# A change to a kernel

A Trainium2 kernel in raw Bass. Each change is traced through the code before it is run; then its result is given, and at the end why.

## The inputs

The reference program's inputs, by name, type and shape:

~~~text
x: float32 [1354, 256]
adj: float32 [1354, 1354]
L0_gnn_W_sa: float32 [256, 256]
L0_gnn_a_sa: float32 [1, 512]
L0_gnn_W_gcnb: float32 [256, 256]
L0_gnn_b_gcnb: float32 [256]
L0_gnn_Wa: float32 [1, 512]
L0_gnn_ba: float32 [1]
L0_gnn_Wb: float32 [1, 512]
L0_gnn_bb: float32 [1]
L0_ffn_gate_w: float32 [256, 16]
L0_ffn_routing_bias: float32 [16]
L0_ffn_w1: float32 [16, 256, 1365]
L0_ffn_w2: float32 [16, 256, 1365]
L0_ffn_w3: float32 [16, 1365, 256]
L0_ffn_sw1: float32 [256, 1365]
L0_ffn_sw2: float32 [256, 1365]
L0_ffn_sw3: float32 [1365, 256]
~~~

## The kernel

This version passes the check below. Parts that the changes do not touch are left out, as marked.

~~~python
from contextlib import ExitStack
import concourse.bass as bass
from concourse import mybir
F32 = mybir.dt.float32
F32R = mybir.dt.float32r
U32 = mybir.dt.uint32
I32 = mybir.dt.int32
ALU = mybir.AluOpType
ACT = mybir.ActivationFunctionType
AX = mybir.AxisListType
P = 128
EPS = 1e-5
ATTN_EPS = 1e-5
TOPK = 4
def cdiv(a, b):
    return -(-a // b)
def hidden_chunks(hidden):
    return [min(P, cdiv(hidden, 8) * 8 - c) for c in range(0, hidden, P)]
def graph_attention_and_routed_experts(nc, x, adjT, w_sa, w_saT, w_gcn, a_cols, attn_cols,
                                       attn_bias, gcn_bias, gate_w, routing_bias, w_ffn, hidden, out):
    NTOK, D = out.shape
    NT = x.shape[0] // P
    NPAD = NT * P
    LAST = NTOK - (NT - 1) * P
    KD = D // P
    NE = gate_w.shape[1]
    NEXP = NE + 1
    CHUNKS = hidden_chunks(hidden)
    NC = len(CHUNKS)
    PIECES = [2 * KD * w + D for w in CHUNKS]
    WCOLS = sum(PIECES)
    AT = [sum(PIECES[:j]) for j in range(NC)]
    LOW_DVE = list(range(0, NC, 4))
    LOW_POOL = [j for j in range(NC) if j % 4]
    EVEN, ODD = (NC + 1) // 2, NC // 2
    WIDE = 3
    SHARED = [WIDE] * (NT // WIDE) + ([NT % WIDE] if NT % WIDE else [])
    NSH = len(SHARED)
    BLOCK = WIDE * P
    DIGIT = 4
    PER_WORD = 24 // DIGIT
    WORDS = cdiv(NE, PER_WORD)
    LAG = 2
    MAX_ROUTED = TOPK * NTOK // P + 2 * NE
    XS_TILES = MAX_ROUTED + WIDE
    MAXB = NT
    PW = D + 1 + NE
    STAGE = 4
    GROUPS = [(0, 6), (6, 9), (9, NT)]
    GROUP_ENDS = [b - 1 for _, b in GROUPS]
    ROUTE = {7: (0, 1), 8: (2, 3), 9: (4, 5)}
    MID, LATE = (tuple(range(*g)) for g in GROUPS[1:])
    def before(j, ring):
        return max(c for c in range(NC) if c % ring == j % ring)
    xs = nc.dram_tensor("expert_inputs", [XS_TILES * P, PW], F32, kind="Internal").ap()
    sums = nc.dram_tensor("token_sums", [NPAD + P, D], F32, kind="Internal").ap()
    with ExitStack() as ctx:
        def sem(name):
            return ctx.enter_context(nc.semaphore(name))
        def sb(name, shape, dt=F32):
            return ctx.enter_context(nc.sbuf_tensor(name, shape, dt))
# ... lines 62 to 106 left out
        def gsb(name, shape, dt=F32):
            return graph.enter_context(nc.sbuf_tensor(name, shape, dt))
# ... lines 109 to 121 left out
        def rsb(name, shape, dt=F32):
            return rows.enter_context(nc.sbuf_tensor(name, shape, dt))
# ... lines 124 to 127 left out
        cwl = rsb("cwl", [P, KD, 2 * D], F32R)
        cv = rsb("cv", [P, KD, 6])
        wsT = rsb("wsT", [P, KD, D])
        ac = rsb("ac", [P, KD, 2])
# ... lines 132 to 136 left out
        def esb(name, shape, dt=F32):
            return experts.enter_context(nc.sbuf_tensor(name, shape, dt))
        WH, WL = [esb("w_high0", [P, WCOLS], F32R)], [esb("w_low0", [P, WCOLS], F32R)]
        stage = [esb(f"stage{i}", [P, max(PIECES)]) for i in range(STAGE)]
        WH += [esb("w_high1", [P, WCOLS], F32R)]
        WL += [esb("w_low1", [P, WCOLS], F32R)]
# ... lines 143 to 154 left out
        ps = [ctx.enter_context(nc.psum_tensor(f"bank{i}", [P, 512], F32)) for i in range(8)]
        A_BANK, B_BANK, Y_BANK, X_BANK = (0, 2), (1, 3), (4, 5, 6), 7
# ... lines 157 to 160 left out
        var_ready, std_ready = sem("var_ready"), sem("std_ready")
        xn1_ready, xnT_psum, xnTh_ready, xnT_ready = (
            sem("xn1_ready"), sem("xnT_psum"), sem("xnTh_ready"), sem("xnT_ready"))
        u_psum, u_ready, cwh_ready, cw_ready = sem("u_psum"), sem("u_ready"), sem("cwh_ready"), sem("cw_ready")
        node_psum, node_act, node_dve = sem("node_psum"), sem("node_act"), sem("node_dve")
        srep_ready, srow_psum, srow_ready = sem("srep_ready"), sem("srow_psum"), sem("srow_ready")
# ... lines 167 to 171 left out
        gate_psum, gate_read, chosen_ready, pos_psum = (
            sem("gate_psum"), sem("gate_read"), sem("chosen_ready"), sem("pos_psum"))
        counts_ready, slots_ready = sem("counts_ready"), sem("slots_ready")
        gshift, gexp_ready = sem("gshift"), sem("gexp_ready")
        adj_free = sem("adj_free")
        rows_filled = sem("rows_filled")
        stage_in = [sem(f"stage_in{i}") for i in range(STAGE)]
        high_dve, high_act, low_dve, low_pool = sem("high_dve"), sem("high_act"), sem("low_dve"), sem("low_pool")
        x_loaded, xT_psum, xTf_ready, xTh_ready, xT_ready = (
            sem("x_loaded"), sem("xT_psum"), sem("xTf_ready"), sem("xTh_ready"), sem("xT_ready"))
        gate_done, up_done, silu_done, h_done = sem("gate_done"), sem("up_done"), sem("silu_done"), sem("h_done")
        hh_ready, hl_ready, down_done = sem("hh_ready"), sem("hl_ready"), sem("down_done")
        meta_read, meta_ready, pos_read = sem("meta_read"), sem("meta_ready"), sem("pos_read")
        y_taken, y_stored, out_stored = sem("y_taken"), sem("y_stored"), sem("out_stored")
        rows_moved = sem("rows_moved")
        SCATTERS = NT * TOPK
        FILLS = [(r, min(4, XS_TILES - r)) for r in range(0, XS_TILES, 4)]
        def norm_bank(t):
            if t in LATE:
                return X_BANK, (t - LATE[0]) * KD * P, NT
            if t in MID:
                q = t - MID[0] + 1
                return 3 + q // 2, q % 2 * KD * P, LATE[0]
            return 3 + t % 2, 0, t + 1
        def gate_bank(t):
            if t in LATE:
                return X_BANK, (t - LATE[0]) * NE, NT
            if t in MID:
                return 5, (t - MID[0]) * NE, LATE[0]
            return 5 + t % 2, 0, t + 1
        def low_wait(eng, e, j):
            done, mine = (low_pool, LOW_POOL) if j % 4 else (low_dve, LOW_DVE)
            eng.wait_ge(done, e * len(mine) + (mine.index(j) + 1))
        def low_wait_before(eng, e, j):
            done, mine = (low_pool, LOW_POOL) if j % 4 else (low_dve, LOW_DVE)
            eng.wait_ge(done, (e - 1) * len(mine) + (mine.index(j) + 1))
        def high_wait(eng, e, j):
            if j % 2:
                eng.wait_ge(high_act, e * ODD + (j // 2 + 1))
            else:
                eng.wait_ge(high_dve, e * EVEN + (j // 2 + 1))
        def stage_wait(eng, e, j):
            uses = len(range(j % STAGE, NC, STAGE))
            eng.wait_ge(stage_in[j % STAGE], e * (16 * uses) + 16 * (j // STAGE + 1))
        def piece(buf, j):
            return buf[:, AT[j]:AT[j] + PIECES[j]]
        def raw(j):
            return stage[j % STAGE][:, 0:PIECES[j]]
        SPLIT_AT = {0: (0, 1), **{c: (c + 1,) for c in range(1, NC - 4)}, NC - 4: (NC - 3, NC - 2), NC - 3: (NC - 1,)}
        TAKE_X = (5, 7)
        X_PARTS = [(0, NT // 2), (NT // 2, NT)]
        TAKE_X_FIRST = (7, 9)
        def pieces_at(c, prep):
            return () if prep is None else SPLIT_AT.get(c, ())
        def load_words(eng, name):
            word = [eng.alloc_register(f"{name}_word{i}") for i in range(WORDS)]
            for i, w in enumerate(word):
                eng.reg_load(w, words_i[0:1, i:i + 1])
            regs = (word, *(eng.alloc_register(f"{name}_{what}") for what in ("odd", "more", "more_now")))
            take_digit(eng, regs)
            return regs
        def take_digit(eng, regs):
            word, odd_next, more_next, more_now = regs
            whole = (1 << (DIGIT * PER_WORD)) - 1
            lowest = eng.snap(word[0], min_val=0, max_val=whole)
            eng.reg_mov(odd_next, lowest & 1)
            eng.reg_mov(more_next, (lowest >> 1) & ((1 << (DIGIT - 1)) - 1))
            for i, w in enumerate(word):
                eng.reg_alu(w, w, DIGIT, ALU.logical_shift_right)
                if i + 1 < WORDS:
                    after = eng.snap(word[i + 1], min_val=0, max_val=whole)
                    eng.reg_add(w, w, (after & ((1 << DIGIT) - 1)) << (DIGIT * (PER_WORD - 1)))
        def go_on(eng, regs):
            _, _, more_next, more_now = regs
            eng.reg_mov(more_now, more_next)
            take_digit(eng, regs)
        def is_odd(eng, regs):
            return eng.snap(regs[1], min_val=0, max_val=1) > 0
        def blocks_more(eng, regs):
            return eng.snap(regs[3], min_val=0, max_val=MAXB // 2)
        block = ctx.enter_context(nc.Block())
        @block.sync
        def _(sp):
# ... lines 255 to 259 left out
            sp.dma_start(ac[:, :, :], a_cols.rearrange("(k p) n -> p k n", p=P)).then_inc(par_in, 16)
            sp.dma_start(cv[:, :, 0:4], attn_cols.rearrange("(k p) n -> p k n", p=P)).then_inc(par_in, 16)
            sp.dma_start(gatew[:, :, :], gate_w.rearrange("(k p) n -> p k n", p=P)).then_inc(par_in, 16)
            sp.dma_start(adj_sb[:, :, :], adjT.rearrange("(n p) i -> p n i", p=P)).then_inc(adj_in, 16)
# ... lines 264 to 267 left out
            for r, n in FILLS:
                sp.dma_start(xs[r * P:(r + n) * P, :].rearrange("(q p) d -> p q d", p=P),
                             fill[:, :].unsqueeze(1).to_broadcast([P, n, PW])).then_inc(rows_filled, 16)
            sp.dma_start(sums[NPAD:NPAD + P, :], fill[:, 0:D]).then_inc(y_stored, 16)
            sp.wait_ge(rows_filled, 16 * len(FILLS))
            sp.wait_ge(y_stored, 16)
            sp.wait_ge(adj_free, 1)
            def load_expert(e):
                for j in range(NC):
                    if j >= STAGE:
                        low_wait(sp, e, j - STAGE)
                    elif not (isinstance(e, int) and e == 0):
                        low_wait_before(sp, e, before(j, STAGE))
                    src = w_ffn[e, :, AT[j]:AT[j] + PIECES[j]] if isinstance(e, int) else \
                        w_ffn[bass.ds(e, 1), :, AT[j]:AT[j] + PIECES[j]].rearrange("e p n -> (e p) n")
                    sp.dma_start(raw(j), src).then_inc(stage_in[j % STAGE], 16)
            load_expert(0)
            load_expert(1)
            with sp.Fori(2, NEXP) as e:
                load_expert(e)
            sp.wait_ge(counts_ready, 1)
            total = sp.value_load(total_i[0:1, 0:1], min_val=NT + NE, max_val=NT + MAX_ROUTED)
            all_added = sp.alloc_register("all_added")
# ... lines 291 to 297 left out
        def _(pool):
# ... lines 299 to 324 left out
            def split_low(e, p, j):
                high_wait(pool, e, j)
                pool.tensor_tensor(piece(WL[p], j), raw(j), piece(WH[p], j).bitcast(F32),
                                   ALU.subtract).then_inc(low_pool, 1)
            for j in LOW_POOL:
                split_low(0, 0, j)
            pool.wait_ge(slots_ready, 1)
            pool.wait_ge(rows_filled, 16 * len(FILLS))
            for n in range(NT):
                r = LAST if n == NT - 1 else P
                for k in range(TOPK):
                    pool.indirect_dma_start(
                        out=xs[:, :], out_offset=bass.IndirectOffsetOnAxis(ap=slot_i[0:r, k, n:n + 1], axis=0),
                        in_=xn[0:r, n, :], in_offset=None).then_inc(rows_moved, 16)
            for j in LOW_POOL:
                split_low(1, 1, j)
            tile_no = pool.alloc_register("pool_tile")
            pool.reg_mov(tile_no, NT + 1)
            added = pool.alloc_register("rows_added")
            pool.reg_mov(added, 16 * SCATTERS)
            def add_rows(size):
                for t in range(size):
                    pool.wait_ge(y_taken, pool.snap(tile_no, min_val=NT + 1, max_val=NT + MAX_ROUTED))
                    pool.reg_add(tile_no, tile_no, 1)
                    pool.wait_ge(rows_moved, added)
                    pool.reg_add(added, added, 16)
                    pool.indirect_dma_start(
                        out=sums[:, :], out_offset=bass.IndirectOffsetOnAxis(ap=dest[:, t:t + 1], axis=0),
                        in_=ysb[:, t, :], in_offset=None, compute_op=ALU.add).then_inc(rows_moved, 16)
            def expert(e, p):
                if p is not None:
                    for j in LOW_POOL:
                        split_low(e + 1, p, j)
                first_odd = is_odd(pool, regs)
                go_on(pool, regs)
                with pool.If(first_odd):
                    add_rows(WIDE)
                with pool.Else():
                    add_rows(2)
                more = blocks_more(pool, regs)
                with pool.If(more > 0):
                    with pool.Fori(0, more):
                        add_rows(2)
                with pool.Else():
                    pass
            regs = load_words(pool, "pool")
            with pool.Fori(0, (NE - 2) // 2) as q:
                expert(q * 2 + 1, 0)
# ... lines 373 to 376 left out
        def _(act):
# ... lines 378 to 386 left out
            def take_srow(b):
                c, w = b * 512, min(512, NPAD - b * 512)
                act.wait_ge(srow_psum, cdiv(c + w, P))
                act.activation(srow[:, c:c + w], ps[b][:, 0:w], ACT.Copy).then_inc(srow_ready, 1)
            for n in range(NT):
                act.wait_ge(node_psum, n + 1)
                act.activation(node[:, n, 0:D], ps[3 + n % 2][:, 0:D], ACT.Copy)
                act.activation(node_adj[:, n, 0:D], ps[3 + n % 2][:, D:2 * D], ACT.Copy).then_inc(node_act, 1)
                if n >= 5 and n % 4 == 1:
                    take_srow(n // 4 - 1)
            take_srow(2)
            act.wait_ge(srow_ready, 3)
            act.wait_ge(node_dve, NT)
            def score(n):
                act.activation(e_sb[:, n, :], srow[:, :], ACT.Identity, bias=scol[:, n, 3:4]).then_inc(score_v, 1)
# ... lines 402 to 409 left out
            def split_high(e, p, j):
                stage_wait(act, e, j)
                act.activation(piece(WH[p], j), raw(j), ACT.Copy).then_inc(high_act, 1)
            def take_xT(g, half):
                act.wait_ge(xT_psum, g * 2 + (half + 1))
                if half == 0:
                    act.activation(xTf[:, :, 0:2 * P], ps[X_BANK][:, :].rearrange("p (k t) -> p k t", k=KD),
                                   ACT.Copy).then_inc(xTf_ready, 1)
                else:
                    act.activation(xTf[:, :, 2 * P:BLOCK], ps[X_BANK][:, 0:KD * P].rearrange("p (k t) -> p k t", k=KD),
                                   ACT.Copy).then_inc(xTf_ready, 1)
            def high_xT(k):
                act.activation(xTh[:, k, :], xTf[:, k, :], ACT.Copy).then_inc(xTh_ready, 1)
            act.wait_ge(att_sum, 1)
            act.activation(att[:, :, :], att[:, :, :], ACT.Sigmoid).then_inc(att_ready, 1)
            for n in range(NT):
# ... lines 426 to 429 left out
                if n == NT - 1:
                    take_xT(0, 0)
                    take_xT(0, 1)
                    act.wait_ge(xTf_ready, 2)
                    for k in range(KD):
                        high_xT(k)
# ... lines 436 to 440 left out
            def load_rows(t):
                act.dma_start(xg[:, :, :], xs[bass.ds((t - NT) * P, BLOCK), :].rearrange("(q p) d -> p q d", p=P))\
                    .then_inc(x_loaded, 16)
            def store_own(g):
                act.wait_ge(y_taken, sum(SHARED[:g + 1]))
                first_row, size = sum(SHARED[:g]) * P, SHARED[g]
                act.dma_start(sums[first_row:first_row + size * P, :].rearrange("(q p) d -> p q d", p=P),
                              ysb[:, 0:size, :]).then_inc(y_stored, 16)
            def compute(g, t, size, prep, first=False, rows_next=True, regs=None):
                if rows_next:
                    act.wait_ge(xT_psum, g * 2 + 2)
                    if not isinstance(g, int):
                        act.wait_ge(meta_read, g + (1 - NSH))
                    load_rows(t + size)
                n = size * P
                def high(c):
                    act.wait_ge(h_done, g * NC + (c + 1))
                    if c >= 2:
                        act.wait_ge(down_done, g * NC + (c - 1))
                    elif not first:
                        act.wait_ge(down_done, g * NC)
                    r = CHUNKS[c]
                    act.activation(hh[0:r, c % 2, 0:n], hid[0:r, c % 2, 0:n], ACT.Copy).then_inc(hh_ready, 1)
                for c in range(NC):
                    if c == 2 and isinstance(g, int) and g:
                        store_own(g - 1)
                    act.wait_ge(gate_done, g * NC + (c + 1))
                    if c >= 2:
                        act.wait_ge(hl_ready, g * NC + (c - 1))
                    elif not first:
                        act.wait_ge(hl_ready, g * NC)
                    r = CHUNKS[c]
                    act.activation(hid[0:r, c % 2, 0:n], ps[A_BANK[c % 2]][0:r, 0:n], ACT.Silu).then_inc(silu_done, 1)
                    if c:
                        high(c - 1)
                    if c == 3 and regs is not None:
                        go_on(act, regs)
                    for j in pieces_at(c, prep):
                        if j % 2:
                            split_high(prep[0], prep[1], j)
                    take_x = TAKE_X_FIRST if first else TAKE_X
                    if first and c == 4:
                        act.wait_ge(gshift, 1)
                        act.activation(top[:, :, 0:TOPK], top[:, :, 0:TOPK], ACT.Exp).then_inc(gexp_ready, 1)
                    if c == take_x[0]:
                        act.wait_ge(xT_ready, g * KD + KD)
                        take_xT(g + 1, 0)
                    if c == take_x[1]:
                        take_xT(g + 1, 1)
                act.wait_ge(up_done, g * NC + NC)
                act.wait_ge(xTf_ready, g * 2 + 4)
                high_xT(0)
                high(NC - 1)
                for k in range(1, KD):
                    high_xT(k)
            for g, size in enumerate(SHARED):
                if g == NSH - 1:
                    act.wait_ge(rows_moved, 16 * SCATTERS)
                compute(g, NT - size, size, (1, 1) if g == NSH - 2 else None, first=g == 0,
                        rows_next=g == NSH - 1)
            store_own(NSH - 1)
            act.wait_ge(counts_ready, 1)
            act.wait_ge(y_stored, 16 * (NSH + 1))
            block_no, tile_no = act.alloc_register("act_block"), act.alloc_register("act_tile")
            act.reg_mov(block_no, NSH)
            act.reg_mov(tile_no, NT)
            def routed(size, prep, regs=None):
                compute(act.snap(block_no, min_val=NSH, max_val=NSH + MAX_ROUTED // 2),
                        act.snap(tile_no, min_val=NT, max_val=NT + MAX_ROUTED - size), size, prep, regs=regs)
                act.reg_add(block_no, block_no, 1)
                act.reg_add(tile_no, tile_no, size)
            def expert(e, nxt):
                with act.If(is_odd(act, regs)):
                    routed(WIDE, nxt, regs)
                with act.Else():
                    routed(2, nxt, regs)
                more = blocks_more(act, regs)
                with act.If(more > 0):
                    with act.Fori(0, more):
                        routed(2, None)
                with act.Else():
                    pass
            regs = load_words(act, "act")
            with act.Fori(0, (NE - 2) // 2) as q:
                expert(q * 2 + 1, (q * 2 + 2, 0))
                expert(q * 2 + 2, (q * 2 + 3, 1))
            expert(NEXP - 2, (NEXP - 1, 0))
            expert(NEXP - 1, None)
        @block.vector
        def _(dve):
            steps = [0]
            def link(ins):
                steps[0] += 1
                ins.then_inc(dve_step, 1)
                dve.wait_ge(dve_step, steps[0])
            for i, (a, b) in enumerate(X_PARTS):
                dve.wait_ge(x_in[i], 16)
# ... lines 538 to 543 left out
            dve.tensor_scalar(rstd[:, :], mv[:, :, 1], EPS, None, ALU.add).then_inc(var_ready, 1)
            dve.wait_ge(std_ready, 1)
            link(dve.reciprocal(rstd[:, :], rstd[:, :]))
            for n in range(NT):
                dve.tensor_scalar(xn[:, n, 0:D], xres[:, n, :], mv[:, n, 0:1], rstd[:, n:n + 1],
                                  ALU.subtract, ALU.mult).then_inc(xn1_ready, 1)
            dve.wait_ge(cwh_ready, 1)
            dve.tensor_tensor(cwl[:, :, :], cw[:, :, :], cwh[:, :, :].bitcast(F32), ALU.subtract).then_inc(cw_ready, 1)
            dve.memset(node[:, :, D:D + 1], 1.0)
            for n in range(NT):
                dve.wait_ge(xnTh_ready, n + 1)
                cols = slice(n * P, (n + 1) * P)
                dve.tensor_tensor(xnTl[:, :, cols], ps[n % 4][:, 0:KD * P].rearrange("p (k t) -> p k t", k=KD),
                                  xnTh[:, :, cols].bitcast(F32), ALU.subtract).then_inc(xnT_ready, 1)
            dve.wait_ge(u_psum, 1)
            dve.tensor_copy(cv[:, :, 4:6], ps[7][:, 0:2 * KD].rearrange("p (k c) -> p k c", k=KD)).then_inc(u_ready, 1)
            for n in range(NT):
                dve.wait_ge(node_psum, n + 1)
                dve.tensor_copy(node_adj[:, n, D:D + 2], ps[5 + n % 2][:, 0:2])
                dve.tensor_copy(scol[:, n, :], ps[5 + n % 2][:, 2:6]).then_inc(node_dve, 1)
                dve.wait_ge(node_dve, n + 1)
                if n >= 2:
                    dve.wait_ge(srow_psum, n - 1)
                dve.tensor_copy(srep[:, n % 2, :], scol[:, n, 2:3].to_broadcast([P, P])).then_inc(srep_ready, 1)
            dve.wait_ge(adj_in, 16)
            def mask(n):
                dve.wait_ge(score_e, n + 1)
                dve.scalar_tensor_tensor(out=e_sb[:, n, :], in0=adj_sb[:, n, :], scalar=0.0, in1=e_sb[:, n, :],
                                         op0=ALU.not_equal, op1=ALU.mult).then_inc(e_ready, 1)
            for n in range(NT):
                dve.wait_ge(score_v, n + 1)
                dve.scalar_tensor_tensor(out=e_sb[:, n, :], in0=e_sb[:, n, :], scalar=0.01, in1=e_sb[:, n, :],
                                         op0=ALU.mult, op1=ALU.max).then_inc(score_w, 1)
                if n:
                    mask(n - 1)
# ... lines 579 to 589 left out
            def mix(n):
                pa = ps[n % 3]
                dve.wait_ge(xa_psum, n + 1)
                link(dve.tensor_scalar(small[:, n, 0:1], pa[:, D:D + 1], ATTN_EPS, None, ALU.add))
                link(dve.reciprocal(small[:, n, 1:2], small[:, n, 0:1]))
                link(dve.tensor_tensor(small[:, n, 2:3], small[:, n, 1:2], att[:, n, 0:1], ALU.mult))
                dve.scalar_tensor_tensor(out=z[:, n % 2, :], in0=pa[:, 0:D], scalar=small[:, n, 2:3],
                                         in1=xb[:, n, 0:D], op0=ALU.mult, op1=ALU.add).then_inc(z_ready, 1)
            def add_graph(n):
                dve.wait_ge(gn_ready, n + 1)
                link(dve.tensor_tensor(xres[:, n, :], xres[:, n, :], z[:, n % 2, :], ALU.add))
                link(dve.bn_stats(stats[:, n, :], xres[:, n, :]))
                link(dve.bn_aggr(mv[:, n, :], stats[:, n, :]))
                last = dve.tensor_scalar(rstd[:, n:n + 1], mv[:, n, 1:2], EPS, None, ALU.add)
                if n in GROUP_ENDS:
                    last.then_inc(var_ready, 1)
            def norm(n):
                firsts = [a for a, _ in GROUPS]
                if n in firsts:
                    q = firsts.index(n)
                    dve.wait_ge(std_ready, 2 + q)
                    part = slice(*GROUPS[q])
                    link(dve.reciprocal(rstd[:, part], rstd[:, part]))
                dve.tensor_scalar(xn[:, n, 0:D], xres[:, n, :], mv[:, n, 0:1], rstd[:, n:n + 1],
                                  ALU.subtract, ALU.mult).then_inc(xn2_ready, 1)
            def take_xT2(n):
                bank, o, count = norm_bank(n)
                dve.wait_ge(xT2_psum, count)
                dve.tensor_copy(xT2[:, n % 3, :, :], ps[bank][:, o:o + KD * P].rearrange("p (k t) -> p k t", k=KD))\
                    .then_inc(xT2_ready, 1)
            def route(n):
                bank, o, count = gate_bank(n)
                dve.wait_ge(gate_psum, count)
                dve.tensor_tensor(gates[:, n, :], ps[bank][:, o:o + NE], rbias[:, :], ALU.add).then_inc(gate_read, 1)
                dve.wait_ge(gate_read, n + 1)
                link(dve.max(top[:, n, :], gates[:, n, :]))
                link(dve.max_index(top_i[:, n, :], top[:, n, :], gates[:, n, :]))
            def low_xT(g, k):
                dve.wait_ge(xTh_ready, g * KD + (k + 1))
                dve.tensor_tensor(xTl[:, k, :], xTf[:, k, :], xTh[:, k, :].bitcast(F32), ALU.subtract)\
                    .then_inc(xT_ready, 1)
            def split(e, p, j):
                if j % 2 == 0:
                    stage_wait(dve, e, j)
                    dve.tensor_copy(piece(WH[p], j), raw(j)).then_inc(high_dve, 1)
                if j % 4 == 0:
                    high_wait(dve, e, j)
                    dve.tensor_tensor(piece(WL[p], j), raw(j), piece(WH[p], j).bitcast(F32), ALU.subtract)\
                        .then_inc(low_dve, 1)
            for i in range(NT - 1):
                mix(i)
                if i:
                    add_graph(i - 1)
                for t in ROUTE.get(i, ()):
                    norm(t)
                for t in ROUTE.get(i - 1, ()):
                    take_xT2(t)
                for t in ROUTE.get(i - 2, ()):
                    route(t)
                if i:
                    split(0, 0, i - 1)
            mix(NT - 1)
            add_graph(NT - 2)
            for j in range(NT - 2, NC):
                split(0, 0, j)
            add_graph(NT - 1)
            for t in ROUTE[NT - 2]:
                take_xT2(t)
            for t in ROUTE[NT - 3]:
                route(t)
            for k in range(KD):
                low_xT(0, k)
            for t in MID:
                norm(t)
            for t in ROUTE[NT - 2]:
                route(t)
            for t in MID:
                take_xT2(t)
            def norm_late():
                for n in LATE:
                    norm(n)
            def take_late():
                for n in MID:
                    route(n)
                for n in LATE:
                    take_xT2(n)
            def choose():
                for n in LATE:
                    route(n)
                dve.wait_ge(numbers, 9 + PER_WORD)
                dve.wait_ge(masks, 3)
# ... lines 681 to 692 left out
            def count_tiles():
                dve.wait_ge(pos_psum, 1)
                each = ps[X_BANK][:, NT * NE:2 * NT * NE].rearrange("p (n e) -> p n e", n=NT)
                for n in range(NT):
                    link(dve.tensor_tensor(base[:, n + 1, :], base[:, n, :], each[:, n, :], ALU.add))
                earlier = ps[X_BANK][:, 0:NT * NE].rearrange("p (n e) -> p n e", n=NT)
                dve.tensor_tensor(slot[:, :, :], earlier, base[:, 0:NT, :], ALU.add).then_inc(pos_read, 1)
                dve.wait_ge(pos_read, 1)
            def count_blocks():
# ... lines 702 to 717 left out
                dve.tensor_copy(words_i[:, :], words[0:1, :])
                dve.tensor_copy(total_i[:, :], total_f[0:1, :]).then_inc(counts_ready, 1)
            def find_slots():
                link(dve.tensor_tensor(slot0[:, :], tiles_to[:, :], ntile[:, :], ALU.subtract))
                link(dve.tensor_scalar(slot0[:, :], slot0[:, :], float(P), None, ALU.mult))
                link(dve.tensor_tensor(slot[:, :, :], slot[:, :, :], slot0[:, :].unsqueeze(1).to_broadcast([P, NT, NE]),
                                       ALU.add))
                link(dve.tensor_tensor(pick[:, :, :, :], onehot[:, :, :, :],
                                       slot[:, :, :].unsqueeze(1).to_broadcast([P, TOPK, NT, NE]), ALU.mult))
                link(dve.tensor_reduce(slot_k[:, :, :], pick[:, :, :, :], AX.X, ALU.add))
                link(dve.tensor_copy(slot_i[:, :, :], slot_k[:, :, :]))
# ... lines 729 to 740 left out
            ROUTING = {0: norm_late, 1: take_late, 2: choose, 4: count_tiles, 5: count_blocks, 6: find_slots, 7: weigh}
            def compute(g, t, size, e, prep, regs=None):
                n = size * P
                if e is not None:
                    dve.tensor_copy(meta[:, :, :], xg[:, :, D:PW]).then_inc(meta_read, 1)
                def low(c):
                    r = CHUNKS[c]
                    dve.wait_ge(hh_ready, g * NC + (c + 1))
                    dve.tensor_tensor(hl[0:r, c % 2, 0:n], hid[0:r, c % 2, 0:n], hh[0:r, c % 2, 0:n].bitcast(F32),
                                      ALU.subtract).then_inc(hl_ready, 1)
                for c in range(NC):
                    r = CHUNKS[c]
                    dve.wait_ge(up_done, g * NC + (c + 1))
                    dve.wait_ge(silu_done, g * NC + (c + 1))
                    dve.tensor_tensor(hid[0:r, c % 2, 0:n], hid[0:r, c % 2, 0:n], ps[B_BANK[c % 2]][0:r, 0:n], ALU.mult)\
                        .then_inc(h_done, 1)
                    if c:
                        low(c - 1)
                    if c == 3 and regs is not None:
                        go_on(dve, regs)
                    for j in pieces_at(c, prep):
                        split(prep[0], prep[1], j)
                    if isinstance(g, int) and g == 0 and c in ROUTING:
                        ROUTING[c]()
                    if e is not None and c == 4:
                        dve.wait_ge(meta_read, g + (1 - NSH))
                        dve.wait_ge(rows_moved, t * 16 + 16 * (SCATTERS - NT))
                        dve.tensor_copy(dest[:, :], meta[:, :, 0])
                        dve.tensor_copy(wcol[:, :], meta[:, :, bass.ds(e, 1)].rearrange("p q a -> p (q a)"))\
                            .then_inc(meta_ready, 1)
                low_xT(g + 1, 0)
                low(NC - 1)
                for k in range(1, KD):
                    low_xT(g + 1, k)
                dve.wait_ge(down_done, g * NC + NC)
                if e is None:
                    dve.wait_ge(y_stored, g * 16 + 16)
                    for q in range(size):
                        dve.tensor_tensor(ysb[:, q, :], ps[Y_BANK[q]][:, 0:D], xres[:, t + q, :], ALU.add)\
                            .then_inc(y_taken, 1)
                else:
                    dve.wait_ge(meta_ready, g + (1 - NSH))
                    for q in range(size):
                        dve.tensor_scalar(ysb[:, q, :], ps[Y_BANK[q]][:, 0:D], wcol[:, q:q + 1], None, ALU.mult)\
                            .then_inc(y_taken, 1)
            for g, size in enumerate(SHARED):
                compute(g, sum(SHARED[:g]), size, None, (1, 1) if g == NSH - 2 else None)
            block_no, tile_no = dve.alloc_register("dve_block"), dve.alloc_register("dve_tile")
            dve.reg_mov(block_no, NSH)
            dve.reg_mov(tile_no, NT)
            def routed(size, e, prep, regs=None):
                compute(dve.snap(block_no, min_val=NSH, max_val=NSH + MAX_ROUTED // 2),
                        dve.snap(tile_no, min_val=NT, max_val=NT + MAX_ROUTED - size), size, e, prep, regs=regs)
                dve.reg_add(block_no, block_no, 1)
                dve.reg_add(tile_no, tile_no, size)
            def expert(e, nxt):
                with dve.If(is_odd(dve, regs)):
                    routed(WIDE, e, nxt, regs)
                with dve.Else():
                    routed(2, e, nxt, regs)
                more = blocks_more(dve, regs)
                with dve.If(more > 0):
                    with dve.Fori(0, more):
                        routed(2, e, None)
                with dve.Else():
                    pass
            dve.wait_ge(counts_ready, 1)
            regs = load_words(dve, "dve")
            with dve.Fori(0, (NE - 2) // 2) as q:
                expert(q * 2 + 1, (q * 2 + 2, 0))
                expert(q * 2 + 2, (q * 2 + 3, 1))
            expert(NEXP - 2, (NEXP - 1, 0))
            expert(NEXP - 1, None)
        @block.tensor
        def _(pe):
            pe.wait_ge(masks, 1)
            def w_columns():
                pe.wait_ge(par_in, 16 * 6)
                for c in range(KD):
                    for k in range(KD):
                        last = pe.matmul(ps[7][:, 2 * c:2 * c + 2], wsT[:, k, c * P:(c + 1) * P], ac[:, k, :],
                                         start=(k == 0), stop=(k == KD - 1))
                last.then_inc(u_psum, 1)
            def transpose_xn(n):
                pe.wait_ge(xn1_ready, n + 1)
                if n >= 4:
                    pe.wait_ge(xnT_ready, n - 3)
                for k in range(KD):
                    last = pe.transpose(ps[n % 4][:, k * P:(k + 1) * P], xn[:, n, k * P:(k + 1) * P], ident[:, :])
                last.then_inc(xnT_psum, 1)
            def node_row(n):
                cols = slice(n * P, (n + 1) * P)
                pe.wait_ge(xnT_ready, n + 1)
                if n >= 2:
                    pe.wait_ge(node_act, n - 1)
                    pe.wait_ge(node_dve, n - 1)
                for k in range(KD):
                    for m, (a, w) in enumerate(((xnTh, cwh), (xnTl, cwh), (xnTh, cwl))):
                        pe.matmul(ps[3 + n % 2][:, :], a[:, k, cols], w[:, k, :],
                                  start=(k == 0 and m == 0), stop=(k == KD - 1 and m == 2))
                for k in range(KD):
                    for m, a in enumerate((xnTh, xnTl)):
                        last = pe.matmul(ps[5 + n % 2][:, 0:6], a[:, k, cols].bitcast(F32), cv[:, k, :],
                                         start=(k == 0 and m == 0), stop=(k == KD - 1 and m == 1))
                last.then_inc(node_psum, 1)
            def left_row(n):
                pe.wait_ge(srep_ready, n + 1)
                pe.matmul(ps[n // 4][:, n % 4 * P:(n % 4 + 1) * P], srep[:, n % 2, :], ident[:, :],
                          start=True, stop=True).then_inc(srow_psum, 1)
            for n in range(NT):
                transpose_xn(n)
                if n == 3:
                    w_columns()
            pe.wait_ge(u_ready, 1)
            pe.wait_ge(cw_ready, 1)
            for n in range(NT):
                node_row(n)
                if n:
                    left_row(n - 1)
            left_row(NT - 1)
            pe.wait_ge(adj_in, 16)
            pe.wait_ge(node_act, NT)
            pe.wait_ge(node_dve, NT)
            for i in range(NT):
                if i >= 2:
                    pe.wait_ge(xb_ready, i - 1)
                for n in range(NT):
                    last = pe.matmul(ps[3 + i % 2][:, 0:D + 2], adj_sb[:, n, i * P:(i + 1) * P], node_adj[:, n, :],
                                     start=(n == 0), stop=(n == NT - 1))
                last.then_inc(xb_psum, 1)
            def gate(t):
                pe.wait_ge(xT2_ready, t + 1)
                if t in ROUTE[NT - 2] or t not in MID + LATE and t >= 2:
                    pe.wait_ge(gate_read, t - 1)
                bank, o, _ = gate_bank(t)
                for k in range(KD):
                    last = pe.matmul(ps[bank][:, o:o + NE], xT2[:, t % 3, k, :], gatew[:, k, :],
                                     start=(k == 0), stop=(k == KD - 1))
                last.then_inc(gate_psum, 1)
            def transpose_norm(t):
                pe.wait_ge(xn2_ready, t + 1)
                if t < MID[0] and t >= 2:
                    pe.wait_ge(xT2_ready, t - 1)
                bank, o, _ = norm_bank(t)
                for k in range(KD):
                    last = pe.transpose(ps[bank][:, o + k * P:o + (k + 1) * P], xn[:, t, k * P:(k + 1) * P], ident[:, :])
                last.then_inc(xT2_psum, 1)
            for i in range(NT):
# ... lines 889 to 897 left out
                last.then_inc(xa_psum, 1)
                for t in ROUTE.get(i - 2, ()):
                    gate(t)
                for t in ROUTE.get(i - 1, ()):
                    if t == 0:
                        pe.wait_ge(xb_ready, NT)
                    transpose_norm(t)
            def transpose_x(half, rows):
                tiles = (0, 1) if half == 0 else (2,)
                for q in tiles:
                    for k in range(KD):
                        o = (k * len(tiles) + q % 2) * P if half == 0 else k * P
                        last = pe.transpose(ps[X_BANK][:, o:o + P], rows(q)[:, k * P:(k + 1) * P], ident[:, :])
                last.then_inc(xT_psum, 1)
            def own_rows(g):
                first = sum(SHARED[:g])
                return lambda q: xn[:, min(first + q, NT - 1), :]
            def scattered_rows(q):
                return xg[:, q, :]
            def up(p, g, c, n):
                r, at = CHUNKS[c], AT[c]
                for m, (bank, done) in enumerate(((A_BANK, gate_done), (B_BANK, up_done))):
                    terms = [(w, x, k) for w, x in ((WH, xTh), (WL, xTh), (WH, xTl)) for k in range(KD)]
                    for s, (w, x, k) in enumerate(terms):
                        if c == 0 and m == 0 and s == 2 * KD:
                            pe.wait_ge(xT_ready, g * KD + KD)
                        o = at + (m * KD + k) * r
                        last = pe.matmul(ps[bank[c % 2]][0:r, 0:n], w[p][:, o:o + r], x[:, k, 0:n],
                                         start=(s == 0), stop=(s == len(terms) - 1))
                    last.then_inc(done, 1)
            def down(p, g, c, size):
                r, o = CHUNKS[c], AT[c] + 2 * KD * CHUNKS[c]
                pe.wait_ge(hh_ready, g * NC + (c + 1))
                for q in range(size):
                    for s, w in enumerate((WL, WH)):
                        pe.matmul(ps[Y_BANK[q]][:, 0:D], hh[0:r, c % 2, q * P:(q + 1) * P], w[p][0:r, o:o + D],
                                  start=(c == 0 and s == 0), stop=False)
                pe.wait_ge(hl_ready, g * NC + (c + 1))
                for q in range(size):
                    last = pe.matmul(ps[Y_BANK[q]][:, 0:D], hl[0:r, c % 2, q * P:(q + 1) * P], WH[p][0:r, o:o + D],
                                     start=False, stop=(c == NC - 1))
                last.then_inc(down_done, 1)
            def transpose_mid():
                pe.wait_ge(xT2_ready, MID[0])
                for t in MID:
                    transpose_norm(t)
            def middle():
                pe.wait_ge(gate_read, MID[0])
                for t in MID:
                    gate(t)
                pe.wait_ge(xTf_ready, 2)
                for t in LATE:
                    transpose_norm(t)
            def gate_late():
                pe.wait_ge(xT2_ready, NT)
                for t in LATE:
                    gate(t)
            def positions():
                pe.wait_ge(masks, 3)
                pe.wait_ge(chosen_ready, 1)
                pe.wait_ge(gate_read, NT)
                picked = chosen[:, :, :].rearrange("p n e -> p (n e)")
                pe.matmul(ps[X_BANK][:, 0:NT * NE], tri[:, :], picked, start=True, stop=True)
                pe.matmul(ps[X_BANK][:, NT * NE:2 * NT * NE], ones[:, :], picked, start=True, stop=True)\
                    .then_inc(pos_psum, 1)
            ROUTING = {0: transpose_mid, 1: middle, 2: gate_late, 3: positions}
            def compute(g, t, size, p, e, next_rows, loaded, regs=None):
                first = isinstance(g, int) and g == 0
                take_x = TAKE_X_FIRST if first else TAKE_X
                pe.wait_ge(xTh_ready, g * KD + KD)
                for c in range(NC + LAG):
                    if c < NC:
                        if e is not None:
                            low_wait(pe, e, c)
                        if c == 1 and first:
                            pe.wait_ge(xT2_ready, LATE[0])
                        if c >= 2:
                            pe.wait_ge(h_done, g * NC + (c - 1))
                        up(p, g, c, size * P)
                    if first and c in ROUTING:
                        ROUTING[c]()
                    if c == 3 and regs is not None:
                        go_on(pe, regs)
                    if c == LAG and first:
                        pe.wait_ge(gate_read, LATE[0])
                    elif c == LAG:
                        pe.wait_ge(y_taken, t)
                    if c >= LAG:
                        down(p, g, c - LAG, size)
                    if c == take_x[0]:
                        if loaded:
                            pe.wait_ge(x_loaded, g * 16 + 16 * (2 - NSH))
                        elif g == 0:
                            pe.wait_ge(pos_read, 1)
                        transpose_x(0, next_rows)
                    if c == take_x[1]:
                        pe.wait_ge(xTf_ready, g * 2 + 3)
                        transpose_x(1, next_rows)
            transpose_x(0, own_rows(0))
            for t in ROUTE[NT - 2]:
                gate(t)
            pe.wait_ge(xTf_ready, 1)
            transpose_x(1, own_rows(0))
            pe.wait_ge(z_ready, NT)
            for g, size in enumerate(SHARED):
                last_own = g == NSH - 1
                compute(g, sum(SHARED[:g]), size, 0, 0 if g == 0 else None,
                        scattered_rows if last_own else own_rows(g + 1), last_own)
            block_no, tile_no = pe.alloc_register("pe_block"), pe.alloc_register("pe_tile")
            pe.reg_mov(block_no, NSH)
            pe.reg_mov(tile_no, NT)
            def routed(size, p, e, regs=None):
                compute(pe.snap(block_no, min_val=NSH, max_val=NSH + MAX_ROUTED // 2),
                        pe.snap(tile_no, min_val=NT, max_val=NT + MAX_ROUTED - size), size, p, e, scattered_rows, True, regs)
                pe.reg_add(block_no, block_no, 1)
                pe.reg_add(tile_no, tile_no, size)
            def expert(e, p):
                with pe.If(is_odd(pe, regs)):
                    routed(WIDE, p, e, regs)
                with pe.Else():
                    routed(2, p, e, regs)
                more = blocks_more(pe, regs)
                with pe.If(more > 0):
                    with pe.Fori(0, more):
                        routed(2, p, None)
                with pe.Else():
                    pass
            pe.wait_ge(counts_ready, 1)
            regs = load_words(pe, "pe")
            with pe.Fori(0, (NE - 2) // 2) as q:
                expert(q * 2 + 1, 1)
                expert(q * 2 + 2, 0)
            expert(NEXP - 2, 1)
            expert(NEXP - 1, 0)
def _layout(inputs):
    import numpy as np
    a = {k: np.asarray(v) for k, v in inputs.items()}
    n, d = a["x"].shape
    pad = cdiv(n, P) * P
    x = np.zeros((pad, d), a["x"].dtype)
    x[:n] = a["x"]
    adj = np.zeros((pad, pad), a["adj"].dtype)
    adj[:n, :n] = a["adj"].T
# ... lines 1041 to 1047 left out
    def wide(w, axis, n):
        widths = [(0, 0)] * 3
        widths[axis] = (0, n - h)
        return np.pad(w, widths)
# ... lines 1052 to 1070 left out
def kernel(**inputs):
# ... lines 1072 to 1077 left out
    for name, a in _layout(inputs).items():
        arrays[f"in_{name}"] = np.ascontiguousarray(a)
        args.append(nc.dram_tensor(f"in_{name}", a.shape, mybir.dt.from_np(a.dtype), kind="ExternalInput").ap())
    out = nc.dram_tensor("out", shape, F32, kind="ExternalOutput").ap()
# ... lines 1082 to 1086 left out
~~~

## The check

Each version is built for the chip and then run in the instruction-level simulator with its race detector on. The run must end, and the outputs must be finite and agree with the reference within bounds. A version can fail by a data race, a semaphore race, a deadlock, NaN or inf, wrong values, a read of memory that it has not written, or a refusal by the build. The simulator fills memory that was never written with NaN and refuses most reads of bytes that still belong to an earlier tile. The race detector takes semaphore waits and drains, with what follows from them, as order. Queue order serves between TensorE's matmuls and transposes, except in the row-tile case below; on another engine it does not order a compute instruction's write after an earlier compute instruction's read, whatever the distance. It also counts as data races, when nothing orders them, two engines on one PSUM bank and 32-partition quadrant, reads included; two matmuls from different row tiles of one tiling mode into one bank and quadrant; and two Pool instructions in which different Q7 cores both read or both write the same 16 partitions, the cores being counted from each operand's start partition. A wait on an engine's compute instruction covers its earlier compute instructions. Most reads of SBUF or PSUM bytes last written under another tensor's name are refused, padding included.

## Change 1, to the kernel above

~~~diff
--- before.py
+++ after.py
@@ -340,6 +340,7 @@
                 split_low(1, 1, j)
             tile_no = pool.alloc_register("pool_tile")
             pool.reg_mov(tile_no, NT + 1)
+            pool.wait_ge(y_stored, 16 * (NSH + 1))
             added = pool.alloc_register("rows_added")
             pool.reg_mov(added, 16 * SCATTERS)
             def add_rows(size):
@@ -475,6 +476,9 @@
                         high(c - 1)
                     if c == 3 and regs is not None:
                         go_on(act, regs)
+                    elif c == 3 and isinstance(g, int) and g == NSH - 2:
+                        act.wait_ge(counts_ready, 1)
+                        regs_read.append(load_words(act, "act"))
                     for j in pieces_at(c, prep):
                         if j % 2:
                             split_high(prep[0], prep[1], j)
@@ -493,14 +497,14 @@
                 high(NC - 1)
                 for k in range(1, KD):
                     high_xT(k)
+            regs_read = []
             for g, size in enumerate(SHARED):
                 if g == NSH - 1:
                     act.wait_ge(rows_moved, 16 * SCATTERS)
                 compute(g, NT - size, size, (1, 1) if g == NSH - 2 else None, first=g == 0,
                         rows_next=g == NSH - 1)
             store_own(NSH - 1)
-            act.wait_ge(counts_ready, 1)
-            act.wait_ge(y_stored, 16 * (NSH + 1))
+            regs, = regs_read
             block_no, tile_no = act.alloc_register("act_block"), act.alloc_register("act_tile")
             act.reg_mov(block_no, NSH)
             act.reg_mov(tile_no, NT)
@@ -520,7 +524,6 @@
                         routed(2, None)
                 with act.Else():
                     pass
-            regs = load_words(act, "act")
             with act.Fori(0, (NE - 2) // 2) as q:
                 expert(q * 2 + 1, (q * 2 + 2, 0))
                 expert(q * 2 + 2, (q * 2 + 3, 1))
@@ -555,8 +558,9 @@
                 cols = slice(n * P, (n + 1) * P)
                 dve.tensor_tensor(xnTl[:, :, cols], ps[n % 4][:, 0:KD * P].rearrange("p (k t) -> p k t", k=KD),
                                   xnTh[:, :, cols].bitcast(F32), ALU.subtract).then_inc(xnT_ready, 1)
-            dve.wait_ge(u_psum, 1)
-            dve.tensor_copy(cv[:, :, 4:6], ps[7][:, 0:2 * KD].rearrange("p (k c) -> p k c", k=KD)).then_inc(u_ready, 1)
+                if n == 5:
+                    dve.wait_ge(u_psum, 1)
+                    dve.tensor_copy(cv[:, :, 4:6], ps[7][:, 0:2 * KD].rearrange("p (k c) -> p k c", k=KD)).then_inc(u_ready, 1)
             for n in range(NT):
                 dve.wait_ge(node_psum, n + 1)
                 dve.tensor_copy(node_adj[:, n, D:D + 2], ps[5 + n % 2][:, 0:2])
@@ -649,16 +653,16 @@
                 if i:
                     split(0, 0, i - 1)
             mix(NT - 1)
+            for t in ROUTE[NT - 2]:
+                take_xT2(t)
             add_graph(NT - 2)
+            for k in range(KD):
+                low_xT(0, k)
+            add_graph(NT - 1)
+            for t in ROUTE[NT - 3]:
+                route(t)
             for j in range(NT - 2, NC):
                 split(0, 0, j)
-            add_graph(NT - 1)
-            for t in ROUTE[NT - 2]:
-                take_xT2(t)
-            for t in ROUTE[NT - 3]:
-                route(t)
-            for k in range(KD):
-                low_xT(0, k)
             for t in MID:
                 norm(t)
             for t in ROUTE[NT - 2]:
@@ -758,19 +762,22 @@
                         low(c - 1)
                     if c == 3 and regs is not None:
                         go_on(dve, regs)
+                    elif c == 3 and isinstance(g, int) and g == NSH - 2:
+                        dve.wait_ge(counts_ready, 1)
+                        regs_read.append(load_words(dve, "dve"))
                     for j in pieces_at(c, prep):
                         split(prep[0], prep[1], j)
                     if isinstance(g, int) and g == 0 and c in ROUTING:
                         ROUTING[c]()
                     if e is not None and c == 4:
+                        dve.wait_ge(y_stored, 16 * (NSH + 1))
                         dve.wait_ge(meta_read, g + (1 - NSH))
                         dve.wait_ge(rows_moved, t * 16 + 16 * (SCATTERS - NT))
                         dve.tensor_copy(dest[:, :], meta[:, :, 0])
                         dve.tensor_copy(wcol[:, :], meta[:, :, bass.ds(e, 1)].rearrange("p q a -> p (q a)"))\
                             .then_inc(meta_ready, 1)
-                low_xT(g + 1, 0)
                 low(NC - 1)
-                for k in range(1, KD):
+                for k in range(KD):
                     low_xT(g + 1, k)
                 dve.wait_ge(down_done, g * NC + NC)
                 if e is None:
@@ -783,8 +790,10 @@
                     for q in range(size):
                         dve.tensor_scalar(ysb[:, q, :], ps[Y_BANK[q]][:, 0:D], wcol[:, q:q + 1], None, ALU.mult)\
                             .then_inc(y_taken, 1)
+            regs_read = []
             for g, size in enumerate(SHARED):
                 compute(g, sum(SHARED[:g]), size, None, (1, 1) if g == NSH - 2 else None)
+            regs, = regs_read
             block_no, tile_no = dve.alloc_register("dve_block"), dve.alloc_register("dve_tile")
             dve.reg_mov(block_no, NSH)
             dve.reg_mov(tile_no, NT)
@@ -804,8 +813,6 @@
                         routed(2, e, None)
                 with dve.Else():
                     pass
-            dve.wait_ge(counts_ready, 1)
-            regs = load_words(dve, "dve")
             with dve.Fori(0, (NE - 2) // 2) as q:
                 expert(q * 2 + 1, (q * 2 + 2, 0))
                 expert(q * 2 + 2, (q * 2 + 3, 1))
@@ -838,6 +845,7 @@
                     for m, (a, w) in enumerate(((xnTh, cwh), (xnTl, cwh), (xnTh, cwl))):
                         pe.matmul(ps[3 + n % 2][:, :], a[:, k, cols], w[:, k, :],
                                   start=(k == 0 and m == 0), stop=(k == KD - 1 and m == 2))
+                pe.wait_ge(u_ready, 1)
                 for k in range(KD):
                     for m, a in enumerate((xnTh, xnTl)):
                         last = pe.matmul(ps[5 + n % 2][:, 0:6], a[:, k, cols].bitcast(F32), cv[:, k, :],
@@ -851,7 +859,6 @@
                 transpose_xn(n)
                 if n == 3:
                     w_columns()
-            pe.wait_ge(u_ready, 1)
             pe.wait_ge(cw_ready, 1)
             for n in range(NT):
                 node_row(n)
@@ -978,6 +985,9 @@
                         ROUTING[c]()
                     if c == 3 and regs is not None:
                         go_on(pe, regs)
+                    elif c == 3 and isinstance(g, int) and g == NSH - 2:
+                        pe.wait_ge(counts_ready, 1)
+                        regs_read.append(load_words(pe, "pe"))
                     if c == LAG and first:
                         pe.wait_ge(gate_read, LATE[0])
                     elif c == LAG:
@@ -994,15 +1004,17 @@
                         pe.wait_ge(xTf_ready, g * 2 + 3)
                         transpose_x(1, next_rows)
             transpose_x(0, own_rows(0))
+            pe.wait_ge(xTf_ready, 1)
+            transpose_x(1, own_rows(0))
             for t in ROUTE[NT - 2]:
                 gate(t)
-            pe.wait_ge(xTf_ready, 1)
-            transpose_x(1, own_rows(0))
             pe.wait_ge(z_ready, NT)
+            regs_read = []
             for g, size in enumerate(SHARED):
                 last_own = g == NSH - 1
                 compute(g, sum(SHARED[:g]), size, 0, 0 if g == 0 else None,
                         scattered_rows if last_own else own_rows(g + 1), last_own)
+            regs, = regs_read
             block_no, tile_no = pe.alloc_register("pe_block"), pe.alloc_register("pe_tile")
             pe.reg_mov(block_no, NSH)
             pe.reg_mov(tile_no, NT)
@@ -1022,8 +1034,6 @@
                         routed(2, p, None)
                 with pe.Else():
                     pass
-            pe.wait_ge(counts_ready, 1)
-            regs = load_words(pe, "pe")
             with pe.Fori(0, (NE - 2) // 2) as q:
                 expert(q * 2 + 1, 1)
                 expert(q * 2 + 2, 0)
~~~

### Trace

1. The diff, hunk by hunk.
 - Pool: adds `wait_ge(y_stored, 16 * (NSH + 1))` before the `add_rows` work.
 - ACT `compute`: at `c == 3` of block `NSH - 2`, waits `counts_ready` and reads `words_i` into registers.
 - ACT after the shared blocks: drops the `counts_ready` and `y_stored` waits and the later `load_words`.
 - DVE start: the copy of `ps[7]` into `cv[:, :, 4:6]` (`u_psum`, `u_ready`) moves into the `xnTl` loop at `n == 5`.
 - DVE after `mix(NT - 1)`: reorders `take_xT2`, `add_graph`, `low_xT(0, k)`, `route`, `split` (xT2, xTl, banks 3 to 6).
 - DVE `compute`: early `load_words`, a `y_stored` wait at `c == 4` of routed blocks, `low_xT(g + 1, 0)` after `low(NC - 1)`.
 - PE: `wait_ge(u_ready, 1)` moves from before all `node_row` calls to inside `node_row`, between the bank 3/4 matmuls and the bank 5/6 matmuls.
 - PE: early `load_words`; `transpose_x(1, ...)` (bank 7) before `gate(4)`, `gate(5)`.

2. Sizes. `ROUTE[NT - 2]` and `ROUTE[NT - 3]` need keys among 7, 8, 9, so NT is 10 or 11. ROUTE covers tiles 0 to 5, and its last stage at `ROUTE[NT - 2]` must hold (4, 5), so NT = 11. Then SHARED = [3, 3, 3, 2] and NSH = 4. `ps[3 + n % 2][:, D:2 * D]` in a 512-column bank and `KD * 2 * P` columns in `X_BANK` fit D = 256, KD = 2.

3. Pool's y_stored wait. Increments: 16 from the `sums` fill and 16 from each of four `store_own` calls, 80 in all; the wait asks for 80. Could Pool block something that the stores need? `store_own(3)` needs y_taken at 11 from DVE's block 3. PE's blocks 1 to 3 pass `e=None`, so they take no `low_wait`, and the row scatters come earlier on Pool. No cycle. The adds into `sums` are ordered after the stores by this wait.

4. The ACT waits removed. The removed `y_stored` wait kept DVE from overwriting `ysb` while `store_own(3)` reads it. DVE now takes the same wait at `c == 4`, and `routed` always passes `e`, so every routed block meets it before the `ysb` writes. ACT's `load_rows` reads `xs`, covered by `rows_moved` at g = 3. Closed.

5. Early `load_words`. `counts_ready` is raised once by DVE at g = 0, c = 5; the reads come at g = 2, c = 3. `regs_read` is assigned before the loop that calls `compute`, and exactly one append happens (g = 2, c = 3), so `regs, = regs_read` unpacks. In routed blocks `g` is a snapped value, so `isinstance(g, int)` is false. Inside `count_blocks` part is left out, but the copy to `words_i` precedes the incrementing copy, and a wait on an engine's compute instruction covers its earlier compute instructions. Closed.

6. The `cv` copy at n = 5. PE runs `w_columns()` after `transpose_xn(3)`, raising `u_psum`. DVE at n = 5 waits xnTh_ready 6, which needs transposes 4 and 5, later on PE. So `u_psum` needs nothing from DVE beyond what it already gave. PE reads `cv` only after `u_ready` inside `node_row`; columns 0:4 are covered by `par_in`. The new operand path is sound for `cv` itself.

7. Which other accesses did the old `pe.wait_ge(u_ready, 1)` order? Before the change, `u_ready` rose after the whole DVE loop over n = 0..10, so it also told PE that DVE had finished reading every `ps[n % 4]`. Now it rises after n = 5, and the first matmuls of `node_row` come ahead of it anyway. What is left before `node_row(0)`:
 - `transpose_xn(n)` waits `xnT_ready, n - 3`. n = 4 waits 1; n = 7 waits 4; n = 10 waits 7, so DVE has finished tiles 0 to 6.
 - `pe.wait_ge(cw_ready, 1)`: raised by the `cwl` subtract before the loop starts.
 - `node_row(0)`: `pe.wait_ge(xnT_ready, n + 1)` asks for 1. The `node_act` and `node_dve` waits apply only for n >= 2.

8. Bank by bank. The transposes put tiles 8, 9, 10 in banks 0, 1, 2 and tile 7 in bank 3 (7 % 4 = 3). DVE reads tile 7 with `dve.tensor_tensor(xnTl[:, :, cols], ps[n % 4][:, 0:KD * P]...)`, raising xnT_ready to 8. `node_row(0)` writes `ps[3 + n % 2][:, :]`, which is bank 3, all 512 columns, all four quadrants. The strongest xnT_ready value that PE has waited for is 7. Does anything else carry DVE's n = 7 read to PE? xnTh_ready is waited on by DVE, not PE; the `u_ready` wait comes after the bank 3 matmuls in program order, and at n = 5 it would still be too early. Nothing orders the write after the read. PE may be past transpose 10 as soon as DVE finishes tile 6, exactly when DVE begins its bank 3 read of tile 7.

9. Consequence. Two engines can be on bank 3, same quadrants and same bytes, with no wait between them. The Trainium skill's PSUM page says that the hardware does not arbitrate a TensorE write against a VectorE read on one bank and quadrant, and that it is a collision error. The first matmul has `start=True` and overwrites the transposed tile 7, so a late DVE would also compute a wrong `xnTl`. With NT = 10 the last transpose waits only 6, so the hole would be the same.

10. Other banks. `node_row(1)` writes bank 4, no transpose bank. `node_row(2)` writes bank 3 again behind `node_act` 1 and `node_dve` 1, and DVE's node loop follows its xnTl loop, so only `node_row(0)` is exposed. The bank 7 read at n = 5 precedes later bank 7 users.

11. The DVE reorder after `mix(10)`. `take_xT2(4)` waits xT2_psum 5; PE's transpose of tile 4 follows gates 2 and 3, so xT2 slots 1 and 2 are free. `low_xT(0, k)` waits for ACT, which waits for xT_psum 2. PE now issues both `transpose_x` halves before `gate(4)`, which needs gate_read 3 from `route(2)`. The old PE order with the new DVE order would have been a cycle; the paired move avoids it. ACT's neighbouring lines are partly left out. `low_xT` after `low(NC - 1)` only delays xT_ready, with ACT issuing `high_xT(0)` and `high(NC - 1)` independently.

12. Weighing. The register, y_stored and reorder changes close. The `u_ready` move loses the ordering of `node_row(0)`'s bank 3 write after DVE's read of tile 7. The missing order holds on every schedule and lies early in the kernel, before any later wrong value could be compared. The expected first failure is a data race on PSUM bank 3.

Verdict before the run: it fails with a data race (chance of passing: 4 in 100).

### Result

The version failed with a data race.

~~~text
PsumBankConflict: PSUM bank conflict (core 0): PE WRITE(bank3) and the earlier Activation READ(bank3) both use PSUM bank 3, partitions 0-31, and nothing orders them: the earlier instruction is Activation instruction #10 and engine PE is only synchronized with Activation instructions through #9.
Prior Instruction I-1044 : ACT Activation wait:S[xnT_psum]>=8 out=[dt.float32r@xnTh_set+896:[[2816, 128], [1408, 2], [1, 128]]] in=[dt.float32@bank3_set:[[512, 128], [1, 256]], 0, 1, 0] func=ActivationFunctionType.Copy  update:S[xnTh_ready]++1
Current Instruction I-6422 :  PE Matmult wait:S[xnT_ready]>=1 out=[dt.float32@bank3_set:[[512, 128], [1, 512]]] in=[dt.float32r@cwh_set:[[1024, 128], [1, 512]], dt.float32r@xnTh_set:[[2816, 128], [1, 128]]] start_tensor_calc=True stop_tensor_calc=False tile_size=(128, 128) tile_position=(0, 0) 
~~~

## Trying a fix

Steps 7 and 8 found this hole; the message names tile 7's other bank 3 reader, Activation #10 behind xnT_psum 8, while xnT_ready 7 covers only #9. PE needs xnT_ready 8 before node_row(0), covering both readers, since DVE's subtract waits for xnTh_ready 8.

~~~diff
--- before.py
+++ after.py
@@ -861,4 +861,5 @@
                     w_columns()
             pe.wait_ge(cw_ready, 1)
+            pe.wait_ge(xnT_ready, max(range(3, NT, 4)) + 1)
             for n in range(NT):
                 node_row(n)
~~~

The last transposed tile in bank 3 is 7, so the new wait asks for 8. All transposes and w_columns precede it on PE, so DVE can reach that count without node_row. Tiles 8 to 10 use banks 0 to 2, and left_row waits for srep_ready, raised after DVE's loop. The u_ready wait stays where the change put it. The remaining risk is a second fault in the reorders or among left-out Activation lines. Chance of passing: 84 in 100.

The patched version passed the check.

The run confirms the wait for `xnT_ready` 8, and no second fault showed; it tested none of the other hunks alone, and the patched version was not run on a chip. The patch cures the fault without order beyond need: `node_row(0)` gives up its overlap with the reads of tile 7, while those of tiles 8 to 10 may still overlap. The wait inside `node_row` could be raised instead.

## Why change 1 failed

The rule is from the Trainium skill's PSUM page: a TensorE write against a ScalarE read on one bank and quadrant is not arbitrated. If the two overlap in time on a chip, that raises `PSUM_COLLISION` and mostly gives the reader wrong data.

Before the change, `pe.wait_ge(u_ready, 1)` stood ahead of every `node_row`, and the `cv` copy followed the whole DVE loop, with its `xnTh_ready` waits up to 11. That covered ACT's reads as well as DVE's.

The trace in hindsight. The forecast was right, and step 8 decided it. It named DVE's read of tile 7; the message names ACT's read of the same tile, which the trace never listed, and the same missing count leaves both open. The shapes in the message (2816 = 2 * 1408, 1408 = 11 * 128) confirm step 2's NT = 11 and KD = 2. The patched version's pass settles, for the check and for all hunks together, the doubts about `y_stored`, `load_words` and the DVE and PE reorder. Steps 5 and 11 touched left-out lines but did not rest the verdict on them.

To carry over. When a semaphore wait is moved later or its increment earlier, list every access, read or write, that it ordered by transitivity on all engines, not only those to the buffer it names, and recount the remaining waits against the last users of each reused buffer or PSUM bank.
